# A change to a kernel

A Trainium2 kernel in raw Bass. Each change is traced through the code before it is run; then its result is given, and at the end why.

## The kernel

This version passes the check below. Parts that the changes do not touch are left out, as marked.

~~~python
def build(nc, io, out):
    import concourse.bass as bass
    from concourse import mybir
    from collections import namedtuple
    from contextlib import ExitStack
    F32, F16, BF16, U32, I32 = mybir.dt.float32, mybir.dt.float16, mybir.dt.bfloat16, mybir.dt.uint32, mybir.dt.int32
    ALU = mybir.AluOpType
    ACT = mybir.ActivationFunctionType
    X = mybir.AxisListType.X
    P = 128
    B, N, D = io["x"].shape
    TOK = B * N
    NT = TOK // P
    TPB = N // P
    J = 4
    G = NT // J
    GW = J * P
    KD = D // P
    EPS = 1e-5
# ... lines 20 to 38 left out
    with stack:
        xres = sb("xres", [P, NT, D])
        x0res = sb("x0res", [P, NT, D])
        ident = sb("ident", [P, P])
        eps = sb("eps", [P, 1])
        power = sb("power", [P, 2 * J])
        gate = sb("gate", [P, 4])
# ... lines 46 to 54 left out
        def ln_vector(e, s, n, src, dst, out=None):
            for j in range(J):
                e.bn_stats(stats[:, j, :], src(j)).then_inc(s.ln_stats, 1)
            wait_apart(e, s.ln_stats, 1 + n * J + J)
            for j in range(J):
                e.bn_aggr(moments[:, j, :], stats[:, j, :]).then_inc(s.ln_moments, 1)
# ... lines 61 to 64 left out
            for j in range(J):
                e.tensor_scalar(dst(j), src(j), moments[:, j, 0:1], rstd[:, j:j + 1],
                                ALU.subtract, ALU.mult).then_inc(out or s.ln_out, 1)
# ... lines 68 to 71 left out
        with nc.Block() as block:
            @block.sync
            def _(sp):
                for q in range(4):
                    sp.dma_start(xres[:, q * J:(q + 1) * J, :],
                                 io["x"].rearrange("b (t p) c -> p (b t) c", p=P)[:, q * J:(q + 1) * J, :]).then_inc(s.x_in, 16)
                sp.dma_start(gate[:, 0:2], rows(io["g_xattn"])).then_inc(s.gates_in, 16)
                sp.dma_start(gate[:, 2:4], rows(io["g_ffn"])).then_inc(s.gates_in, 16)
                sp.wait_ge(s.x_in, 1 + 64)
            @block.gpsimd
            def _(pool):
                pool.memset(ident[:], 0.0).then_inc(s.zeroed, 1)
                wait_apart(pool, s.zeroed, 1 + 1)
                pool.affine_select(out=ident[:], in_=ident[:], compare_op=ALU.not_equal, fill=1.0,
                                   base=0, pattern=[[-1, P]], channel_multiplier=1).then_inc(s.ident_done, 1)
                pool.memset(eps[:], EPS).then_inc(s.eps_done, 1)
                pool.memset(power[:], -0.5).then_inc(s.eps_done, 1)
            @block.scalar
            def _(act):
                act.wait_ge(s.gates_in, 1 + 32)
                act.activation(gate[:], gate[:], ACT.Tanh).then_inc(s.tanh_done, 1)
# ... lines 93 to 105 left out
        def tail_weights(phase, name, c, width=P):
# ... lines 107 to 113 left out
            ng = sb(phase + "ng", [P, D], F32, c)
            nb = sb(phase + "nb", [P, D], F32, c)
            b2 = sb(phase + "b2", [P, FC], F32, c)
            aff = sb(phase + "aff", [P, 2, KD], F32, c)
            def ahead(sp, sem):
# ... lines 119 to 123 left out
                sp.dma_start(ng[:], rows(io["L0_xattn_ln2_g"])).then_inc(sem, 16)
                sp.dma_start(nb[:], rows(io["L0_xattn_ln2_b"])).then_inc(sem, 16)
# ... lines 126 to 130 left out
            return (w1, w2, w3, b1, b3, ng, nb, b2, aff), ahead
# ... lines 132 to 180 left out
        with ExitStack() as c:
# ... lines 182 to 194 left out
            s = signals("a1p", LN + " w_in aff_in scaled x0_done z_done zT_done affine_done "
# ... lines 196 to 203 left out
            with nc.Block() as block:
# ... lines 205 to 226 left out
                def _(dve):
                    def first(g):
                        dve.wait_ge(s.ln_out, 1 + g * 12)
                        dve.wait_ge(s.zT_done, 1 + g)
                        ln_vector(dve, s, g * 3, lambda j: xres[:, g * J + j, :], lambda j: h[:, j, :])
# ... lines 232 to 234 left out
                    def step(b, gg, more):
# ... lines 236 to 238 left out
                        ln_vector(dve, s, g * 3 + 2, lambda j: x0res[:, g * J + j, :], lambda j: h[:, j, :])
# ... lines 240 to 242 left out
                        for n in range(8):
                            t, m = n // 4, n % 4
                            dve.wait_ge(s.hi_done, 1 + g * 8 + n + 1)
                            dve.scalar_tensor_tensor(out=parts[:, t, 1, m, :], in0=pps[n % 6][:],
                                                     scalar=SCALE1 if t == 0 else 1.0, in1=parts[:, t, 0, m, :],
                                                     op0=ALU.mult, op1=ALU.subtract).then_inc(s.proj_free_dve, 1)
# ... lines 249 to 254 left out
                def _(pool):
                    wait_apart(pool, s.aff_in, 1 + 96)
                    with pool.Fori(0, B, 1) as b:
                        for gg in range(G // B):
                            g = b * (G // B) + gg
                            for j in range(J):
                                wait_apart(pool, s.ln_out, 1 + g * 12 + 5 + j)
                                pool.tensor_tensor(z[:, j, :], z[:, j, :], ln1g[:], ALU.mult).then_inc(s.scaled, 1)
                                wait_apart(pool, s.scaled, 1 + g * J + j + 1)
                                pool.tensor_tensor(x0res[:, g * J + j, :], z[:, j, :], ln1b[:], ALU.add).then_inc(s.x0_done, 1)
# ... lines 265 to 321 left out
        with ExitStack() as c:
# ... lines 323 to 327 left out
            after = sb("after", [P, P], F32, c)
# ... lines 329 to 351 left out
            with nc.Block() as block:
# ... lines 353 to 416 left out
                def _(dve):
# ... lines 418 to 434 left out
                    def output(tile):
# ... lines 436 to 438 left out
                        dve.tensor_tensor(ores[:, quad, i * P:(i + 1) * P], slots[home(tile)][:, 512:512 + P], rT[:, tile % 2, :],
                                          ALU.mult).then_inc(s.out_done, 1)
# ... lines 441 to 483 left out
                def _(pool):
                    pool.memset(after[:], 0.0).then_inc(s.cleared, 1)
                    pool.wait_ge(s.cleared, 1)
                    pool.affine_select(out=after[:], in_=after[:], compare_op=ALU.is_ge, fill=1.0,
                                       base=0, pattern=[[1, P]], channel_multiplier=-1).then_inc(s.after_ready, 1)
                    pool.wait_ge(s.after_ready, 1)
                    for n in range(UNITS):
# ... lines 491 to 500 left out
                        pool.tensor_tensor(blk, blk, after[:], ALU.mult).then_inc(s.masked, 1)
# ... lines 502 to 505 left out
        def attention_tail(phase, weights, out_T, finish):
            w1, w2, w3, b1, b3, ng, nb, b2, aff = weights
            FC = w3.shape[1]
            OC = HD // P
            with ExitStack() as c:
# ... lines 511 to 518 left out
                stat2 = sb(phase + "st2", [P, J, 6], F32, c)
                mom1 = sb(phase + "mo1", [P, J, 2], F32, c)
                mom2 = sb(phase + "mo2", [P, J, 2], F32, c)
                var = sb(phase + "var", [P, 2, J], F32, c)
                rs1 = sb(phase + "rs1", [P, J], F32, c)
                rs2 = sb(phase + "rs2", [P, J], F32, c)
                tps = [ps(f"{phase}tps{i}", [P, GW], c) for i in range(4)]
                p1 = [ps(f"{phase}p1{i}", [P, 2, D], c) for i in range(2)]
                p3 = [ps(f"{phase}p3{i}", [P, 2, D], c) for i in range(2)]
                s = signals(phase, "@base_done @p1_done @x1_done @stats1 @moments1 @var1 @rstd1 @z_done @z_turned @zT_done "
                            "@h_done @gelu_done @sum1 @sum2 @p3_done @y_done @gated @stats2 @moments2 @var2 @rstd2 @scaled @x_out")
                with nc.Block() as block:
                    @block.gpsimd
                    def _(pool):
                        def base(g):
                            if g > 0:
                                pool.wait_ge(s.x1_done, g * 2)
                            for j in range(J):
                                pool.tensor_tensor(xb[:, j, :], x0res[:, g * J + j, :], b1[:], ALU.add).then_inc(s.base_done, 1)
                        def inverse1(g):
                            pool.wait_ge(s.moments1, g * J + J)
                            pool.tensor_scalar(var[:, 0, :], mom1[:, :, 1], EPS, None, ALU.add).then_inc(s.var1, 1)
                            pool.wait_ge(s.var1, g + 1)
                            if g > 0:
                                pool.wait_ge(s.z_done, g * J)
                            pool.tensor_tensor(rs1[:], var[:, 0, :], power[:, 0:J], ALU.pow).then_inc(s.rstd1, 1)
                        def sums(g):
                            pool.wait_ge(s.x1_done, g * 2 + 2)
                            if g > 0:
                                pool.wait_ge(s.y_done, g * 2)
                            for j in range(J):
                                pool.tensor_tensor(x1c[:, j, :], x1[:, j, :], x0res[:, g * J + j, :], ALU.add).then_inc(s.sum1, 1)
# ... lines 551 to 577 stand in the diff
                                                  ALU.add).then_inc(s.x1_done, 1)
                            for j in range(J):
                                dve.wait_ge(s.x1_done, g * 2 + j // 2 + 1)
                                dve.bn_stats(stat1[:, j, :], x1[:, j, :]).then_inc(s.stats1, 1)
                            for j in range(J):
                                dve.wait_ge(s.stats1, g * J + j + 1)
                                dve.bn_aggr(mom1[:, j, :], stat1[:, j, :]).then_inc(s.moments1, 1)
                            dve.wait_ge(s.rstd1, g + 1)
                            if g > 0:
                                dve.wait_ge(s.z_turned, g * KD)
                            for j in range(J):
                                dve.tensor_scalar(z[:, j, :], x1[:, j, :], mom1[:, j, 0:1], rs1[:, j:j + 1],
                                                  ALU.subtract, ALU.mult).then_inc(s.z_done, 1)
                        def result(g):
                            dve.wait_ge(s.sum2, g * J + J)
# ... lines 593 to 637 stand in the diff
                            if g > 0:
                                act.wait_ge(s.h_done, g * FC)
                            for k in range(KD):
                                act.wait_ge(s.z_turned, g * KD + k + 1)
                                act.activation(zT[:, k, :], tps[k][:], ACT.Identity, bias=aff[:, 1, k:k + 1],
                                               scale=aff[:, 0, k:k + 1]).then_inc(s.zT_done, 1)
                            if g > 0:
                                act.wait_ge(s.p3_done, g * J)
                            for f in range(FC):
                                act.wait_ge(s.h_done, g * FC + f + 1)
                                act.activation(hT[:, f, :], tps[2 + f % 2][:], ACT.Gelu,
                                               bias=b2[:, f:f + 1]).then_inc(s.gelu_done, 1)
# ... lines 650 to 658 stand in the diff
                                mm.then_inc(s.p1_done, 1)
                        def turn_z(g):
                            pe.wait_ge(s.z_done, g * J + J)
                            if g > 0:
                                pe.wait_ge(s.zT_done, g * KD)
                            for k in range(KD):
                                for j in range(J):
                                    mm = pe.transpose(tps[k][:, j * P:(j + 1) * P], z[:, j, k * P:(k + 1) * P], ident[:])
                                mm.then_inc(s.z_turned, 1)
                        def hidden(g):
                            pe.wait_ge(s.zT_done, g * KD + KD)
                            for f in range(FC):
                                if g * FC + f >= 2:
                                    pe.wait_ge(s.gelu_done, g * FC + f - 1)
                                for k in range(KD):
                                    mm = pe.matmul(tps[2 + f % 2][:], w2[:, k, f * P:(f + 1) * P], zT[:, k, :],
                                                   start=(k == 0), stop=(k == KD - 1))
                                mm.then_inc(s.h_done, 1)
                        def project3(g, j):
                            if j == 0:
                                pe.wait_ge(s.gelu_done, g * FC + FC)
                            if g > 0 and j % 2 == 0:
                                pe.wait_ge(s.y_done, g * 2 - 1 + j // 2)
                            for f in range(FC):
                                mm = pe.matmul(p3[j // 2][:, j % 2, :], hT[:, f, j * P:(j + 1) * P], w3[:, f, :],
# ... lines 684 to 694 stand in the diff
                                    turn_z(g + 1)
                release(s)
        attention_tail("t1", t1_weights, lambda t, m: ores[:, t // TPB * MC + m, t % TPB * P:(t % TPB + 1) * P], "norm")
        t1ctx.close()
        def cross_attention(phase, H, DK, src, res, weights, affine, biases, scale, ahead):
            W = H * DK
            MC = W // P
            HQ = P // DK
            NW = HQ * CT
            NP2 = H // 2
            WIDE = 2 * DK
            NC = P // WIDE
            LEAD_X, LEAD_Q, LEAD_S = 10, 6, 2
            y, wq, wk, wv, aff, yaff, bq, bk, bv = weights
            with ExitStack() as c:
                yst = sb(phase + "yst", [P, 6], F32, c)
                ymo = sb(phase + "ymo", [P, 2], F32, c)
                yvar = sb(phase + "yvar", [P, 1], F32, c)
                yrs = sb(phase + "yrs", [P, 1], F32, c)
                yn = sb(phase + "yn", [P, CD], F32, c)
                yT = sb(phase + "yT", [P, P], F32, c)
                ydup = sb(phase + "ydup", [P, B, 2, CT], F32, c)
                hmask = sb(phase + "hmask", [P, HQ], F32, c)
                vmask = sb(phase + "vmask", [P, 2], F32, c)
                ones = sb(phase + "ones", [P, 2, DK], F32, c)
# ... lines 720 to 740 left out
                s = signals(phase, "@next_in @filled @cut @masks_done @y_stats @y_moments @y_var @y_rstd @y_done @y_turned "
                            "@yT_done @ydup_done @kv_made @kT_done @v_done @k_built @v_built @x_stats @x_moments @x_var "
                            "@x_rstd @z_done @z_turned @xT_done @q_done @qT_done @scores @max_done @prob_ready @exp_done "
# ... lines 744 to 751 left out
                with nc.Block() as block:
# ... lines 753 to 756 left out
                    def _(pool):
# ... lines 758 to 760 left out
                        def inverse_deviation(t):
                            pool.wait_ge(s.x_moments, t + 1)
                            r = t % AHEAD
                            pool.tensor_scalar(xvar[:, r:r + 1], xmo[:, r, 1:2], EPS, None, ALU.add).then_inc(s.x_var, 1)
                            pool.wait_ge(s.x_var, t + 1)
                            if t >= AHEAD:
                                pool.wait_ge(s.z_done, t - AHEAD + 1)
                            pool.tensor_tensor(xrs[:, r:r + 1], xvar[:, r:r + 1], power[:, 0:1], ALU.pow).then_inc(s.x_rstd, 1)
                        inverse_deviation(0)
                        if affine:
                            pool.wait_ge(s.y_moments, 1)
                            pool.tensor_scalar(yvar[:], ymo[:, 1:2], EPS, None, ALU.add).then_inc(s.y_var, 1)
                            pool.wait_ge(s.y_var, 1)
                            pool.tensor_tensor(yrs[:], yvar[:], power[:, 0:1], ALU.pow).then_inc(s.y_rstd, 1)
                        for t in range(1, 4):
                            inverse_deviation(t)
                        for mask, width, n in ((hmask, DK, HQ), (vmask, CT, 2)):
                            pool.affine_select(out=mask[:], in_=mask[:], compare_op=ALU.is_ge, fill=0.0, base=0,
                                               pattern=[[-width, n]], channel_multiplier=1).then_inc(s.cut, 1)
                        pool.wait_ge(s.cut, 2)
                        for mask, width, n in ((hmask, DK, HQ), (vmask, CT, 2)):
                            pool.affine_select(out=mask[:], in_=mask[:], compare_op=ALU.is_ge, fill=0.0, base=width - 1,
# ... lines 783 to 788 left out
                        for b in range(B):
                            pool.tensor_tensor(vblk[:, b, :, :, :],
                                               v[:, b, :].rearrange("p (r q d) -> p r q d", r=NP2, q=2),
                                               vmask[:].unsqueeze(1).unsqueeze(3).to_broadcast([P, NP2, 2, DK]),
                                               ALU.mult).then_inc(s.v_built, 1)
# ... lines 794 to 796 left out
                    def _(dve):
                        def y_norm():
                            dve.bn_stats(yst[:], y[:]).then_inc(s.y_stats, 1)
                            dve.wait_ge(s.y_stats, 1)
                            dve.bn_aggr(ymo[:], yst[:]).then_inc(s.y_moments, 1)
                        def y_apply():
                            dve.wait_ge(s.y_rstd, 1)
                            dve.tensor_scalar(yn[:], y[:], ymo[:, 0:1], yrs[:, 0:1], ALU.subtract, ALU.mult).then_inc(s.y_done, 1)
# ... lines 805 to 808 left out
                        def blocks():
                            dve.wait_ge(s.kv_made, 1)
                            for b, bank in enumerate((ops, dps)):
                                if biases:
                                    dve.tensor_tensor(v[:, b, :], bank[:, 0:W], bv[:], ALU.add).then_inc(s.v_done, 1)
# ... lines 814 to 817 left out
                            for b in range(B):
                                for m in range(MC):
                                    dve.tensor_tensor(kblk[:, b, m, :, :],
                                                      kT[:, m, b * CT:(b + 1) * CT].unsqueeze(1).to_broadcast([P, HQ, CT]),
                                                      hmask[:].unsqueeze(2).to_broadcast([P, HQ, CT]), ALU.mult).then_inc(s.k_built, 1)
                        def statistics(t):
                            r = t % AHEAD
                            dve.bn_stats(xst[:, r, :], src(t)).then_inc(s.x_stats, 1)
                            dve.wait_ge(s.x_stats, t + 1)
                            dve.bn_aggr(xmo[:, r, :], xst[:, r, :]).then_inc(s.x_moments, 1)
                        def normalise(t):
# ... lines 829 to 832 left out
                            dve.tensor_scalar(z[:, t % 2, :], src(t), xmo[:, r, 0:1], xrs[:, r:r + 1],
                                              ALU.subtract, ALU.mult).then_inc(s.z_done, 1)
                        def top(t):
# ... lines 836 to 841 left out
                            dve.tensor_tensor(prob[:, t % 2, :].rearrange("p (h t) -> p h t", h=H),
                                              sps[t % 2][:].rearrange("p (h t) -> p h t", h=H),
                                              nmax[:, t % 2, :].unsqueeze(2).to_broadcast([P, H, CT]),
                                              ALU.add).then_inc(s.prob_ready, 1)
                        def outputs(t):
# ... lines 847 to 850 left out
                            dve.tensor_tensor(res[:, t // TPB * MC:(t // TPB + 1) * MC, at:at + P],
                                              ops[:, 0:MC * P].rearrange("p (m t) -> p m t", m=MC),
                                              rinv[:].rearrange("p (m t) -> p m t", m=MC), ALU.mult).then_inc(s.out_done, 1)
# ... lines 854 to 932 left out
                    def _(pe):
                        def turn_y():
                            if affine:
                                pe.wait_ge(s.y_done, 1)
# ... lines 937 to 951 left out
                        def turn_z(t):
                            pe.wait_ge(s.z_done, t + 1)
# ... lines 954 to 1012 left out
        cross_attention("x2", H1, D1, lambda t: x0res[:, t, :], ores, x2_weights, True, None, SCALE1, t2_ahead)
        attention_tail("t2", t2_weights, lambda t, m: ores[:, t // TPB * MC + m, t % TPB * P:(t % TPB + 1) * P], "gate")
# ... lines 1015 to 1018 left out
        HL, DL = INNER3 // 3 // io["L0_ffn_q_scale"].shape[1], io["L0_ffn_q_scale"].shape[1]
# ... lines 1020 to 1023 left out
        def local_attention(l, ahead):
# ... lines 1025 to 1029 left out
            with ExitStack() as c:
# ... lines 1031 to 1041 left out
                norm = sb(ph + "nm", [P, 2 * HL], F32, c)
# ... lines 1043 to 1072 left out
                with nc.Block() as block:
# ... lines 1074 to 1083 left out
                    def _(pool):
# ... lines 1085 to 1091 left out
                        pool.affine_select(out=maskf[:, 1, 0, :], in_=maskf[:, 1, 0, :], compare_op=ALU.is_ge, fill=NEG,
                                           base=0, pattern=[[1, P]], channel_multiplier=-1).then_inc(s.built2, 1)
                        for w in range(2):
                            pool.affine_select(out=maskf[:, w, 1, :], in_=maskf[:, w, 1, :], compare_op=ALU.is_ge, fill=NEG,
                                               base=0, pattern=[[-1, P]], channel_multiplier=1).then_inc(s.built2, 1)
# ... lines 1097 to 1101 left out
                        if l == 0:
# ... lines 1103 to 1105 left out
                            pool.affine_select(out=shift[:], in_=shift[:], compare_op=ALU.not_equal, fill=1.0,
                                               base=1, pattern=[[-1, P]], channel_multiplier=1).then_inc(s.shift_done, 1)
                            pool.affine_select(out=carry[:, 0:1], in_=carry[:, 0:1], compare_op=ALU.not_equal, fill=1.0,
                                               base=1 - P, pattern=[[-1, 1]], channel_multiplier=1).then_inc(s.shift_done, 1)
# ... lines 1110 to 1115 left out
                        def sines(t):
# ... lines 1117 to 1119 left out
                            for q in range(2):
                                for a in range(2):
                                    pool.tensor_tensor(qs[:, q * HL:(q + 1) * HL, a * 32:(a + 1) * 32],
                                                       qn[:, q * HL:(q + 1) * HL, (1 - a) * 32:(2 - a) * 32],
                                                       sinr[:, t % TPB, q, a * 32:(a + 1) * 32].unsqueeze(1).to_broadcast([P, HL, 32]),
                                                       ALU.mult).then_inc(s.sin_done, 1)
# ... lines 1126 to 1131 left out
                    def _(dve):
                        dve.wait_ge(s.tab_in, 64)
                        for n in range(2):
                            dve.tensor_tensor(cosr[:, :, n, :], cosr[:, :, n, :],
                                              scl[:, n, :].unsqueeze(1).to_broadcast([P, TPB, DL]), ALU.mult).then_inc(s.tab1, 1)
                            for a in range(2):
                                dve.tensor_tensor(sinr[:, :, n, a * 32:(a + 1) * 32], sinr[:, :, n, a * 32:(a + 1) * 32],
                                                  scl[:, n, (1 - a) * 32:(2 - a) * 32].unsqueeze(1).to_broadcast([P, TPB, 32]),
                                                  ALU.mult).then_inc(s.tab1, 1)
# ... lines 1141 to 1156 left out
                        def rotary_sum(t):
# ... lines 1158 to 1161 left out
                            dve.tensor_tensor(qr[:], qc[:], qs[:], ALU.add).then_inc(s.rotated, 1)
                        def outputs(t):
# ... lines 1164 to 1167 left out
                            dve.tensor_tensor(oT[:], bv[:], rT[:], ALU.mult).then_inc(s.o_done, 1)
                        def squares_sum(t):
# ... lines 1170 to 1172 left out
                            dve.tensor_reduce(ssum[:], sq[:].rearrange("p (h d) -> p h d", d=DL), X, ALU.add).then_inc(s.ssum_done, 1)
# ... lines 1174 to 1179 left out
                        def normalise(t):
                            dve.wait_ge(s.norm_done, t + 1)
                            dve.tensor_scalar(rnorm[:], norm[:], 1e-12, None, ALU.max).then_inc(s.clipped, 1)
# ... lines 1183 to 1187 left out
                            dve.tensor_tensor(qn[:], bqk[:].rearrange("p (h d) -> p h d", d=DL),
                                              rnorm[:].unsqueeze(2).to_broadcast([P, 2 * HL, DL]), ALU.mult).then_inc(s.normed, 1)
                        def cosines(t):
                            dve.wait_ge(s.normed, t + 1)
                            dve.tensor_tensor(qc[:].rearrange("p (q h) d -> p q h d", q=2),
                                              qn[:].rearrange("p (q h) d -> p q h d", q=2),
                                              cosr[:, t % TPB, :, :].unsqueeze(2).to_broadcast([P, 2, HL, DL]),
                                              ALU.mult).then_inc(s.cos_done, 1)
                        def residual(t):
                            dve.wait_ge(s.wo_done, t + 1)
                            dve.tensor_tensor(x0res[:, t, :], bz[:, 0:D], x0res[:, t, :], ALU.add).then_inc(s.x_done, 1)
# ... lines 1199 to 1220 left out
                    def _(act):
# ... lines 1222 to 1232 left out
                        def norms(t):
# ... lines 1234 to 1240 left out
                            act.activation(norm[:], ssum[:], ACT.Sqrt).then_inc(s.norm_done, 1)
# ... lines 1242 to 1275 left out
                    def _(pe):
# ... lines 1277 to 1289 left out
                        def turn_x(t):
# ... lines 1291 to 1294 left out
                            for k in range(KD):
                                mm = pe.transpose(bz[:, k * P:(k + 1) * P], x0res[:, t, k * P:(k + 1) * P], ident[:])
# ... lines 1297 to 1413 left out
        def gated_ffn(l, weights):
# ... lines 1415 to 1418 left out
            with ExitStack() as c:
                pair = sb(ph + "pair", [P, J, 2, 6], F32, c)
                mom = sb(ph + "mom", [P, J, 2], F32, c)
                var = sb(ph + "var", [P, J], F32, c)
# ... lines 1423 to 1432 left out
                s = signals(ph, "@late_done @stats @moments @var_done @rstd_done @z_done @z_turned @zT_done @ag_done @gelu_done "
                            "@h_done @base_done @p3_done @x_done @gated")
                with nc.Block() as block:
                    @block.gpsimd
                    def _(pool):
                        def base(g):
                            if g > 0:
                                pool.wait_ge(s.x_done, g * 2)
                            for j in range(J):
                                pool.tensor_tensor(xb[:, j, :], x0res[:, g * J + j, :], b2[:], ALU.add).then_inc(s.base_done, 1)
                        def inverse_deviation(g):
                            pool.wait_ge(s.moments, g * J + J)
                            pool.tensor_scalar(var[:], mom[:, :, 1], EPS, None, ALU.add).then_inc(s.var_done, 1)
                            pool.wait_ge(s.var_done, g + 1)
                            pool.tensor_tensor(rs[:], var[:], power[:, 0:J], ALU.pow).then_inc(s.rstd_done, 1)
                        inverse_deviation(0)
                        for g in range(G):
                            base(g)
# ... lines 1451 to 1453 left out
                    def _(dve):
                        def statistics(g):
                            if g > 0:
                                dve.wait_ge(s.z_done, g * J)
                            for j in range(J):
                                dve.bn_stats(pair[:, j, 0, :], x0res[:, g * J + j, 0:HALF]).then_inc(s.stats, 1)
                            dve.wait_ge(s.late_done, g + 1)
                            for j in range(J):
                                dve.bn_stats(pair[:, j, 1, :], tps[0][:, j * P:(j + 1) * P]).then_inc(s.stats, 1)
                            for j in range(J):
                                dve.wait_ge(s.stats, g * 2 * J + J + j + 1)
                                dve.bn_aggr(mom[:, j, :], pair[:, j, :, :].rearrange("p a s -> p (a s)")).then_inc(s.moments, 1)
                        def normalise(g):
# ... lines 1467 to 1469 left out
                            for j in range(J):
                                dve.tensor_scalar(z[:, j, 0:HALF], x0res[:, g * J + j, 0:HALF], mom[:, j, 0:1], rs[:, j:j + 1],
                                                  ALU.subtract, ALU.mult)
                                dve.tensor_scalar(z[:, j, HALF:D], tps[0][:, j * P:(j + 1) * P], mom[:, j, 0:1], rs[:, j:j + 1],
                                                  ALU.subtract, ALU.mult).then_inc(s.z_done, 1)
                        def gated_product(g, f):
# ... lines 1476 to 1479 left out
                            dve.scalar_tensor_tensor(out=hT[0:n, f, :], in0=pa[f % 2][0:n, :], scalar=b1[0:n, 0, f:f + 1],
                                                     in1=gl[0:n, f % 2, :], op0=ALU.add, op1=ALU.mult).then_inc(s.h_done, 1)
                        def residual(g):
                            dve.wait_ge(s.base_done, g * J + J)
                            for q in range(2):
                                t = g * J + 2 * q
                                dve.wait_ge(s.p3_done, g * J + 2 * q + 2)
                                dve.tensor_tensor(x0res[:, t:t + 2, :], p3[q][:], xb[:, 2 * q:2 * q + 2, :], ALU.add).then_inc(s.x_done, 1)
                            if l == DEPTH - 1:
                                dve.wait_ge(s.x_done, g * 2 + 2)
                                for t in range(g * J, g * J + J):
                                    dve.scalar_tensor_tensor(out=xres[:, t, :], in0=x0res[:, t, :], scalar=gate[:, 2:3],
                                                             in1=xres[:, t, :], op0=ALU.mult, op1=ALU.add).then_inc(s.gated, 1)
# ... lines 1493 to 1517 left out
                    def _(pe):
                        def late(g):
                            if g > 0:
                                pe.wait_ge(s.zT_done, g * KD)
                            for j in range(J):
                                t = g * J + j
                                inner = t % TPB > 0
                                mm = pe.matmul(tps[0][:, j * P:(j + 1) * P], shift[:], x0res[:, t, HALF:D], start=True, stop=not inner)
                                if inner:
                                    mm = pe.matmul(tps[0][:, j * P:(j + 1) * P], carry[:], x0res[:, t - 1, HALF:D], start=False, stop=True)
                            mm.then_inc(s.late_done, 1)
                        def turn(g):
                            pe.wait_ge(s.z_done, g * J + J)
# ... lines 1531 to 1600 left out
        cross_attention("x3", H3, D3, lambda t: xres[:, t, :], ores, x3_weights, False, biases3, D3 ** -0.5, router_ahead)
# ... lines 1602 to 1604 left out
        AROW = D + 1
# ... lines 1606 to 1615 left out
        with ExitStack() as c:
# ... lines 1617 to 1619 left out
            var = sb("r_var", [P, J], F32, c)
# ... lines 1621 to 1661 left out
            sums = p1[0][:, 0, 0:3]
# ... lines 1663 to 1668 left out
            with nc.Block() as block:
# ... lines 1670 to 1689 left out
                def _(pool):
                    def base(g):
                        for j in range(J):
                            pool.tensor_tensor(xres[:, g * J + j, :], xres[:, g * J + j, :], gbo[:], ALU.add).then_inc(s.base_done, 1)
                    def coefficients(g):
                        pool.wait_ge(s.moments, g * J + J)
                        pool.tensor_scalar(var[:], mom[:, g % 2, :, 1], EPS, None, ALU.add).then_inc(s.var_done, 1)
                        pool.wait_ge(s.var_done, g + 1)
                        pool.tensor_tensor(rstd1[:], var[:], power[:, 0:J], ALU.pow).then_inc(s.rstd_done, 1)
                        pool.wait_ge(s.rstd_done, g + 1)
                        pool.tensor_tensor(share[:], mom[:, g % 2, :, 1], rstd1[:], ALU.mult).then_inc(s.ratio1, 1)
                        pool.wait_ge(s.ratio1, g + 1)
                        pool.tensor_tensor(share[:], share[:], rstd1[:], ALU.mult).then_inc(s.ratio2, 1)
                        pool.wait_ge(s.ratio2, g + 1)
                        pool.tensor_scalar(share[:], share[:], EPS, None, ALU.add).then_inc(s.ratio_eps, 1)
                        pool.wait_ge(s.ratio_eps, g + 1)
                        pool.tensor_tensor(rrms[:], share[:], power[:, 0:J], ALU.pow).then_inc(s.rrms_done, 1)
# ... lines 1707 to 1709 left out
                        pool.tensor_tensor(coef[:, g % 2, :], rstd1[:], rrms[:], ALU.mult).then_inc(s.coef_done, 1)
                    pool.wait_ge(s.gbo_done, 1)
                    base(0)
# ... lines 1713 to 1715 left out
                    base(1)
                    for g in range(G):
                        coefficients(g)
                        if g + 2 < G:
                            base(g + 2)
                @block.vector
                def _(dve):
                    def advance(g):
                        for j in range(J):
# ... lines 1725 to 1727 left out
                            dve.scalar_tensor_tensor(out=xres[:, t, :], in0=p1[g % 2 * 2 + j // 2][:, j % 2, :], scalar=gate[:, 1:2],
                                                     in1=xres[:, t, :], op0=ALU.mult, op1=ALU.add).then_inc(s.x_done, 1)
                        for j in range(J):
                            dve.wait_ge(s.x_done, g * J + j + 1)
                            dve.bn_stats(stat[:, j, :], xres[:, g * J + j, :]).then_inc(s.stats, 1)
                        if g >= 2:
                            dve.wait_ge(s.coef_done, g - 1)
                        for j in range(J):
                            dve.wait_ge(s.stats, g * J + j + 1)
                            dve.bn_aggr(mom[:, g % 2, j, :], stat[:, j, :]).then_inc(s.moments, 1)
                        if g >= 2:
                            dve.wait_ge(s.row_done, (g - 1) * J)
                        for j in range(J):
                            dve.wait_ge(s.moments, g * J + j + 1)
                            dve.scalar_tensor_tensor(out=h[:, g % 2, j, :], in0=xres[:, g * J + j, :], scalar=mom[:, g % 2, j, 0:1],
                                                     in1=nw[:], op0=ALU.subtract, op1=ALU.mult).then_inc(s.h_done, 1)
                    def shift(g):
# ... lines 1745 to 1749 left out
                        dve.tensor_tensor(ex[:], plg[:], top[:].unsqueeze(2).to_broadcast([P, J, E]), ALU.add).then_inc(s.shifted, 1)
                    def share_out(g):
                        dve.wait_ge(s.exp_done, g + 1)
                        dve.tensor_reduce(den[:], ex[:], X, ALU.add).then_inc(s.den_done, 1)
# ... lines 1754 to 1759 left out
                        dve.tensor_tensor(row[:, g % 2, :, D:ROW].rearrange("p (h q) e -> p q h e", h=2),
                                          ex[:].rearrange("p (q h) e -> p q h e", h=2),
                                          rden[:].rearrange("p (q h) -> p q h", h=2).unsqueeze(3).to_broadcast([P, 2, 2, E]),
                                          ALU.mult).then_inc(s.probs_done, 1)
                    dve.tensor_scalar(gbo[:], bo[:], gate[:, 1:2], None, ALU.mult).then_inc(s.gbo_done, 1)
# ... lines 1765 to 1772 left out
                    for r in range(CAP // 8):
                        e8 = slice(r * 8, r * 8 + 8)
# ... lines 1775 to 1817 left out
                    dve.tensor_reduce(cnt[:], over[:], X, ALU.add).then_inc(s.counted, 1)
                    dve.tensor_copy(place[:], where8[:]).then_inc(s.placed, 1)
                    dve.wait_ge(s.counted, 1)
                    dve.tensor_tensor(eq[:], cnt[:, 1:2], cnt[:, 0:1], ALU.subtract).then_inc(s.eq_done, 1)
                    dve.wait_ge(s.summed, 1)
                    dve.tensor_scalar(room[:], sums[:, 2:3], -1.0, float(CAP), ALU.mult, ALU.add).then_inc(s.room_done, 1)
                    dve.tensor_copy(below[:], sums[:, 0:2]).then_inc(s.ahead_done, 1)
                    dve.wait_ge(s.ahead_done, 1)
                    dve.tensor_tensor(ahead[:], below[:, 1:2], below[:, 0:1], ALU.subtract).then_inc(s.ahead_done, 1)
                    dve.wait_ge(s.room_done, 1)
                    dve.wait_ge(s.ahead_done, 2)
                    dve.scalar_tensor_tensor(out=first[:], in0=ahead[:], scalar=room[:, 0:1], in1=below[:, 0:1],
                                             op0=ALU.min, op1=ALU.add).then_inc(s.first_done, 1)
                    dve.scalar_tensor_tensor(out=left[:], in0=ahead[:], scalar=-1.0, in1=room[:], op0=ALU.mult, op1=ALU.add).then_inc(s.left_done, 1)
# ... lines 1832 to 1835 left out
                    def rest(n):
                        k = 6 - n
                        dve.wait_ge(s.bits_done, n + 1)
                        dve.scalar_tensor_tensor(out=first[:], in0=bits[:, k:k + 1], scalar=-float(1 << k), in1=first[:],
                                                 op0=ALU.mult, op1=ALU.add).then_inc(s.rest_done, 1)
# ... lines 1841 to 1847 left out
                    dve.tensor_tensor(mine[:], cnt[:, 0:1], take[:], ALU.add).then_inc(s.mine_done, 1)
# ... lines 1849 to 1854 left out
                    dve.scalar_tensor_tensor(out=lane[0][:, H:], in0=place[:], scalar=pick[:, 3 * P + E:3 * P + E + 1], in1=used[:],
                                             op0=ALU.add, op1=ALU.mult).then_inc(s.laned, 1)
                    for n in range(7):
# ... lines 1858 to 1863 left out
                        dve.tensor_tensor(moved[:], a[:, H - sh:H - sh + CAP], a[:, H:], ALU.subtract).then_inc(s.moved_done, 1)
# ... lines 1865 to 1869 left out
                        dve.scalar_tensor_tensor(out=b[:, H:], in0=moved[:], scalar=bits[:, k:k + 1], in1=a[:, H:],
                                                 op0=ALU.mult, op1=ALU.add).then_inc(s.laned, 1)
# ... lines 1872 to 1874 left out
                def _(act):
# ... lines 1876 to 1889 left out
                    def biased(g):
                        act.wait_ge(s.lgT_done, g + 1)
                        q = slice(32 * g, 32 * g + 32)
# ... lines 1893 to 1904 left out
                def _(pe):
# ... lines 1906 to 1932 left out
                    def turn_logits(g):
# ... lines 1934 to 1936 left out
                        q = slice(32 * g, 32 * g + 32)
# ... lines 1938 to 1957 left out
        with ExitStack() as c:
# ... lines 1959 to 1962 left out
            gated = sb("gated", [P, 2, AROW], F32, c)
# ... lines 1964 to 1970 left out
            with nc.Block() as block:
# ... lines 1972 to 1979 left out
                def _(pool):
# ... lines 1981 to 1983 left out
                    for e in range(E):
# ... lines 1985 to 1987 left out
                        pool.indirect_dma_start(out=mixed, out_offset=bass.IndirectOffsetOnAxis(ap=idxT[:, e:e + 1], axis=0),
                                                in_=gated[:, e % 2, :], in_offset=None, compute_op=ALU.add).then_inc(s.added, 16)
                    pool.wait_ge(s.added, 16 * E)
                @block.vector
                def _(dve):
# ... lines 1993 to 1997 left out
                    def weigh(e):
# ... lines 1999 to 2001 left out
                        dve.tensor_copy(gated[:, e % 2, D:AROW], xe[:, e, D + e:D + e + 1]).then_inc(s.gate_done, 1)
                        dve.wait_ge(s.fc2_done, e + 1)
                        dve.tensor_tensor(gated[:, e % 2, 0:D], by[e % 2][:], b2e[:, e, :], ALU.add).then_inc(s.biased, 1)
                        dve.wait_ge(s.biased, e + 1)
                        dve.tensor_scalar(gated[:, e % 2, 0:D], gated[:, e % 2, 0:D], xe[:, e, D + e:D + e + 1], None,
                                          ALU.mult).then_inc(s.weighted, 1)
# ... lines 2008 to 2061 left out
        with ExitStack() as c:
# ... lines 2063 to 2066 left out
            s = signals("f", "in0 in1 in2 in3 none_done total_done inverse_done coef_done x_done x_out")
            got = (s.in0, s.in1, s.in2, s.in3)
            with nc.Block() as block:
                @block.sync
                def _(sp):
# ... lines 2072 to 2074 left out
                    for g in range(G):
                        sp.wait_ge(s.x_done, 1 + g * J + J)
                        sp.dma_start(out.rearrange("b (t p) c -> p (b t) c", p=P)[:, g * J:(g + 1) * J, :],
                                     fin[:, g * J:(g + 1) * J, :]).then_inc(s.x_out, 16)
                    sp.wait_ge(s.x_out, 1 + 16 * G)
# ... lines 2080 to 2101 left out
def shape_constants(tokens=1024, dim=64, window=128):
# ... lines 2103 to 2107 left out
    base = ((half + np.float32(0.4 * dim)) / np.float32(1.4 * dim)).astype(np.float32)
    power = (t - tokens // 2) / np.float32(window // 2)
# ... lines 2110 to 2112 left out
    two = lambda a, b: np.concatenate([a, b], axis=-1)
# ... lines 2114 to 2121 left out
    before = same & (seg[:, None] < seg[None, :])
# ... lines 2123 to 2151 left out
    out = nc.dram_tensor("x_out", inputs["x"].shape, mybir.dt.float32, kind="ExternalOutput").ap()
    build(nc, io, out)
    return run(nc, [arrays], core_ids=[0]).results[0]["x_out"]
~~~

## The check

Each version is built for the chip and then run in the instruction-level simulator with its race detector on. The run must end, and the outputs must be finite and agree with the reference within bounds. A version can fail by a data race, a semaphore race, a deadlock, NaN or inf, wrong values, a read of memory that it has not written, or a refusal by the build. The simulator fills memory that was never written with NaN and refuses most reads of bytes that still belong to an earlier tile.

## Change 1, to the kernel above

~~~diff
--- before.py
+++ after.py
@@ -551,27 +551,34 @@
                             for j in range(J):
                                 pool.wait_ge(s.sum1, g * J + j + 1)
                                 pool.tensor_tensor(x1c[:, j, :], x1c[:, j, :], b3[:], ALU.add).then_inc(s.sum2, 1)
-                        def inverse2(g):
-                            pool.wait_ge(s.moments2, g * J + J)
-                            pool.tensor_scalar(var[:, 1, :], mom2[:, :, 1], EPS, None, ALU.add).then_inc(s.var2, 1)
-                            pool.wait_ge(s.var2, g + 1)
+                        def inverse2(g, q):
+                            two = slice(2 * q, 2 * q + 2)
+                            pool.wait_ge(s.moments2, g * J + 2 * q + 2)
+                            pool.tensor_scalar(var[:, 1, two], mom2[:, two, 1], EPS, None, ALU.add).then_inc(s.var2, 1)
+                            pool.wait_ge(s.var2, g * 2 + q + 1)
                             if g > 0:
-                                pool.wait_ge(s.x_out, g * J)
-                            pool.tensor_tensor(rs2[:], var[:, 1, :], power[:, 0:J], ALU.pow).then_inc(s.rstd2, 1)
-                        base(0)
-                        inverse1(0)
+                                pool.wait_ge(s.x_out, (g - 1) * J + 2 * q + 2)
+                            pool.tensor_tensor(rs2[:, two], var[:, 1, two], power[:, 0:2], ALU.pow).then_inc(s.rstd2, 1)
+                        for g in range(2):
+                            base(g)
+                            inverse1(g)
+                            if g == 0:
+                                sums(0)
                         for g in range(G):
-                            sums(g)
+                            for q in range(2):
+                                inverse2(g, q)
                             if g + 1 < G:
-                                base(g + 1)
-                                inverse1(g + 1)
-                            inverse2(g)
+                                sums(g + 1)
+                            if g + 2 < G:
+                                base(g + 2)
+                                inverse1(g + 2)
                     @block.vector
                     def _(dve):
                         def hidden_input(g):
                             dve.wait_ge(s.base_done, g * J + J)
                             if g > 0:
                                 dve.wait_ge(s.sum1, g * J)
+                                dve.wait_ge(s.z_done, g * J)
                             for q in range(2):
                                 dve.wait_ge(s.p1_done, g * J + 2 * q + 2)
                                 dve.tensor_tensor(x1[:, 2 * q:2 * q + 2, :], p1[q][:], xb[:, 2 * q:2 * q + 2, :],
@@ -593,45 +600,46 @@
                             if g > 0:
                                 dve.wait_ge(s.x_out, g * J)
                             for q in range(2):
+                                two = range(2 * q, 2 * q + 2)
                                 dve.wait_ge(s.p3_done, g * J + 2 * q + 2)
                                 dve.tensor_tensor(y[:, 2 * q:2 * q + 2, :], p3[q][:], x1c[:, 2 * q:2 * q + 2, :],
                                                   ALU.add).then_inc(s.y_done, 1)
-                            if finish == "gate":
-                                for j in range(J):
+                                dve.wait_ge(s.y_done, g * 2 + q + 1)
+                                if finish == "gate":
+                                    for j in two:
+                                        t = g * J + j
+                                        dve.scalar_tensor_tensor(out=xres[:, t, :], in0=y[:, j, :], scalar=gate[:, 0:1],
+                                                                 in1=xres[:, t, :], op0=ALU.mult, op1=ALU.add).then_inc(s.gated, 1)
+                                for j in two:
+                                    if finish == "gate":
+                                        dve.wait_ge(s.gated, g * J + j + 1)
+                                        dve.bn_stats(stat2[:, j, :], xres[:, g * J + j, :]).then_inc(s.stats2, 1)
+                                    else:
+                                        dve.bn_stats(stat2[:, j, :], y[:, j, :]).then_inc(s.stats2, 1)
+                                for j in two:
+                                    dve.wait_ge(s.stats2, g * J + j + 1)
+                                    dve.bn_aggr(mom2[:, j, :], stat2[:, j, :]).then_inc(s.moments2, 1)
+                                if finish == "norm":
+                                    dve.wait_ge(s.moments2, g * J + 2 * q + 2)
+                                    for j in two:
+                                        dve.scalar_tensor_tensor(out=y[:, j, :], in0=y[:, j, :], scalar=mom2[:, j, 0:1], in1=ng[:],
+                                                                 op0=ALU.subtract, op1=ALU.mult).then_inc(s.scaled, 1)
+                                dve.wait_ge(s.rstd2, g * 2 + q + 1)
+                                for j in two:
                                     t = g * J + j
-                                    dve.wait_ge(s.y_done, g * 2 + j // 2 + 1)
-                                    dve.scalar_tensor_tensor(out=xres[:, t, :], in0=y[:, j, :], scalar=gate[:, 0:1],
-                                                             in1=xres[:, t, :], op0=ALU.mult, op1=ALU.add).then_inc(s.gated, 1)
-                            for j in range(J):
-                                if finish == "gate":
-                                    dve.wait_ge(s.gated, g * J + j + 1)
-                                    dve.bn_stats(stat2[:, j, :], xres[:, g * J + j, :]).then_inc(s.stats2, 1)
-                                else:
-                                    dve.wait_ge(s.y_done, g * 2 + j // 2 + 1)
-                                    dve.bn_stats(stat2[:, j, :], y[:, j, :]).then_inc(s.stats2, 1)
-                            for j in range(J):
-                                dve.wait_ge(s.stats2, g * J + j + 1)
-                                dve.bn_aggr(mom2[:, j, :], stat2[:, j, :]).then_inc(s.moments2, 1)
-                            dve.wait_ge(s.moments2, g * J + J)
-                            if finish == "norm":
-                                for j in range(J):
-                                    dve.scalar_tensor_tensor(out=y[:, j, :], in0=y[:, j, :], scalar=mom2[:, j, 0:1], in1=ng[:],
-                                                             op0=ALU.subtract, op1=ALU.mult).then_inc(s.scaled, 1)
-                            dve.wait_ge(s.rstd2, g + 1)
-                            for j in range(J):
-                                t = g * J + j
-                                if finish == "norm":
-                                    dve.wait_ge(s.scaled, g * J + j + 1)
-                                    dve.scalar_tensor_tensor(out=x0res[:, t, :], in0=y[:, j, :], scalar=rs2[:, j:j + 1], in1=nb[:],
-                                                             op0=ALU.mult, op1=ALU.add).then_inc(s.x_out, 1)
-                                else:
-                                    dve.tensor_scalar(x0res[:, t, :], xres[:, t, :], mom2[:, j, 0:1], rs2[:, j:j + 1],
-                                                      ALU.subtract, ALU.mult).then_inc(s.x_out, 1)
+                                    if finish == "norm":
+                                        dve.wait_ge(s.scaled, g * J + j + 1)
+                                        dve.scalar_tensor_tensor(out=x0res[:, t, :], in0=y[:, j, :], scalar=rs2[:, j:j + 1], in1=nb[:],
+                                                                 op0=ALU.mult, op1=ALU.add).then_inc(s.x_out, 1)
+                                    else:
+                                        dve.tensor_scalar(x0res[:, t, :], xres[:, t, :], mom2[:, j, 0:1], rs2[:, j:j + 1],
+                                                          ALU.subtract, ALU.mult).then_inc(s.x_out, 1)
                         hidden_input(0)
+                        hidden_input(1)
                         for g in range(G):
-                            if g + 1 < G:
-                                hidden_input(g + 1)
                             result(g)
+                            if g + 2 < G:
+                                hidden_input(g + 2)
                     @block.scalar
                     def _(act):
                         for g in range(G):
@@ -650,9 +658,9 @@
                     @block.tensor
                     def _(pe):
                         def project1(g):
-                            if g > 0:
-                                pe.wait_ge(s.x1_done, g * 2)
                             for j in range(J):
+                                if g > 0 and j % 2 == 0:
+                                    pe.wait_ge(s.x1_done, g * 2 - 1 + j // 2)
                                 for m in range(OC):
                                     mm = pe.matmul(p1[j // 2][:, j % 2, :], out_T(g * J + j, m), w1[:, m, :],
                                                    start=(m == 0), stop=(m == OC - 1))
@@ -684,11 +692,12 @@
                                                start=(f == 0), stop=(f == FC - 1))
                             mm.then_inc(s.p3_done, 1)
                         project1(0)
+                        project1(1)
                         turn_z(0)
                         for g in range(G):
                             hidden(g)
-                            if g + 1 < G:
-                                project1(g + 1)
+                            if g + 2 < G:
+                                project1(g + 2)
                             for j in range(J):
                                 project3(g, j)
                                 if j == J - 2 and g + 1 < G:
~~~

### Trace

1. Hunks, in order.
 - Pool: `inverse2(g)` becomes `inverse2(g, q)` on column pairs of `var[:, 1]`, `mom2` and `rs2`, so `var2` and `rstd2` now count two per group. The Pool order becomes base(0), inverse1(0), sums(0), base(1), inverse1(1), then per g: inverse2(g,0), inverse2(g,1), sums(g+1), base(g+2), inverse1(g+2).
 - Vector, `hidden_input`: a new `z_done >= g*J` wait before `x1` is rewritten.
 - Vector, `result`: statistics, scaling and output move inside the q loop (y, stat2, mom2, xres, x0res). The driver becomes hidden_input(0), hidden_input(1), then result(g), hidden_input(g+2).
 - TensorE: `project1` waits on `x1_done` per bank pair, and runs two groups ahead.

2. Sizes. J = 4. `biased` slices 32 partitions per group, which suggests G = 4; the inputs' shapes are not printed. The passing code calls `base(0)` and `base(1)` in the router without a guard, so G >= 2 holds for the unguarded `hidden_input(1)`. `tps` fills four banks of 512 fp32, and `p1` and `p3` have four tiles of `[P, 2, D]`. With D = 256 each is exactly one bank, eight in all. No allocation changes.

3. Does the start order deadlock? TensorE runs project1(0), and j=0 has no wait. Vector hidden_input(0) needs base_done 4 and p1_done 2 then 4, so x1_done reaches 2. Its moments1 = 4 lets Pool's inverse1(0) give rstd1 = 1, and z_done reaches 4. Pool's sums(0) needs x1_done 2, giving sum1 = 4 and sum2 = 4. base(1) needs x1_done 2, giving base_done 8. project1(1) needs x1_done >= 1 at j=0 and >= 2 at j=2. turn_z(0) then needs z_done 4. Vector hidden_input(1) needs base_done 8, sum1 4, z_done 4, p1_done 6 and 8. Its rstd1 >= 2 comes from inverse1(1), which needs moments1 8 and z_done 4. Its z_turned >= KD comes from turn_z(0), which stands after project1(1), and that needs nothing later. The start runs through.

4. Trip g = 0. TensorE's hidden(0) needs zT_done KD from ScalarE. project1(2) needs x1_done 3 and 4, which hidden_input(1) posts before any result. project3(0, 0..2) follows, then turn_z(1) with z_done 8 (hidden_input(1)) and zT_done KD, then project3(0,3). Vector result(0) has sum2 4, and p3_done 2 comes before turn_z(1). It posts moments2 = 2. Pool, past inverse1(1), answers in inverse2(0,0): var2 1, rstd2 1. Vector waits `g * 2 + q + 1` = 1. For q=1: p3_done 4, moments2 4, var2 2, rstd2 2. The counts agree.

5. Middle trip. Pool then runs sums(1): x1_done 4, y_done 2. base(2) needs x1_done 4, and inverse1(2) needs moments1 12. Vector hidden_input(2) needs base_done 12, sum1 8, z_done 8, p1_done 10 and 12, rstd1 3, and z_turned 2*KD from turn_z(1). All come from work already ahead. TensorE g=1: project1(3) needs x1_done 5 and 6, from hidden_input(2), which follows result(0), whose p3 work was issued in g=0. project3(1,0) needs y_done 1 and turn_z(2) needs z_done 12. hidden_input(3) needs z_turned 3*KD, from turn_z(2) within trip 1.

6. Last trips with G = 4. At g=2 Pool runs inverse2(2,*) and sums(3), with no base(4). At g=3 only inverse2(3,*) remains. TensorE's g=2 runs turn_z(3), needing z_done 16 from hidden_input(3), issued after result(1). Nothing waits on a dropped call, so no cycle appears.

7. Is `x1` overwritten under a reader? The old project1(g+1) stood after turn_z(g), whose z_done wait covered the normalising read of `x1` through p1_done. project1 now runs earlier, so that cover is gone. The added `dve.wait_ge(s.z_done, g * J)` replaces it. The Pool read is covered by `sum1 >= g*J`. The bn_stats reads precede moments1, hence rstd1 and z_done. The same z_done wait covers the old `mom1` readers; Pool's `mom1` read precedes rstd1, which Vector already waited for.

8. `rs1`, `z` and `xb`: inverse1(g) waits z_done g*J before rewriting `rs1`. The z write waits z_turned g*KD. base(g) waits x1_done g*2, so every read of `xb` for g-1 is complete. `var[:, 0]` is rewritten only after moments1 of a later group, which Vector posts after having waited for the earlier rstd1.

9. PSUM. project1(2) at j=0 writes p1[0] while Vector may still read p1[1]. The PSUM page puts collisions at bank and quadrant. p1[0] and p1[1] are separate tiles, each a full bank. x1_done >= 2g-1+j//2 is exactly the read of that bank for group g-1 (g=2: 3 for p1[0], 4 for p1[1]). Two columns of one bank are written by successive completed accumulation groups, so the second `start` loses nothing. p3 and tps keep their old waits.

10. `x1c` is rewritten by sums(g+1). It waits y_done (g+1)*2, after both reads in result(g). result(g) writes x0res of group g only, after sum2 shows that sums(g) finished reading; sums(g+1) and base(g+2) read other groups.

11. The pairs in `result`, norm. y_done g*2+q+1 precedes bn_stats; stats2 precedes bn_aggr; moments2 precedes the in-place scaling of y, and so implies the bn_stats read is done. `scaled` precedes the output. y for the next group waits x_out g*J.

12. Gate. The explicit moments2 wait is gone there, yet the output reads `mom2`. The Vector page warns that program order alone does not make such a read safe. `dve.wait_ge(s.rstd2, g * 2 + q + 1)` stands before it, and Pool posts that only after moments2 g*J+2q+2, so the order is carried. The `gated` waits cover xres before bn_stats.

13. `rs2` and `var[:, 1]` reuse. Output order is q0 then q1, so x_out (g-1)*J+2q+2 means that pair was read. The earlier pow's read of `var` posted rstd2, which Vector saw before posting later moments2. `power[:, 0:2]` lies in a tile 2J wide. Pool operands all sit in SBUF, and two-column slices are legal. Each changed semaphore has one incrementing engine with ordered posts. `release` and `signals` bodies are left out; nothing printed ties them to a final count.

14. Weighing. The riskiest change is rewriting `x1` with project1 two groups ahead, closed by `dve.wait_ge(s.z_done, g * J)`. Next is the gate path's read of mom2, closed through rstd2. No fault was met, so the forecast is that the version passes.

Verdict before the run: it passes the check (chance of passing: 93 in 100).

### Result

The version passed the check. It also gave the right result on a Trainium2 chip.

## Why change 1 passed

A near version failed with a data race:

~~~text
RaceCondition: Single-core race (core 0)
WRITE(t1x1) without proper synchronization with prior op READ(t1x1) which is DVE instruction #791, but this WRITE is only synchronized with DVE instructions through #790.
Prior Instruction I-9349 : DVE TensorScalarPtr wait:S[t1_rstd1]>=1 out=[dt.float32@t1z_set:[[1024, 128], [1, 256]]] in=[dt.float32@t1x1_set:[[1024, 128], [1, 256]], dt.float32@t1mo1_set:[[8, 128], [1, 1]], dt.float32@t1rs1_set:[[4, 128], [1, 1]]] op0=AluOpType.subtract reverse0=False op1=AluOpType.mult reverse1=False apply_transpose=False is_tensor_scalar_addr=False is_scalar_tensor_tensor=False is_tensor_tensor_scan=False negate_second_output=False  update:S[t1_z_done]++1
[cut]
~~~

From that version to this one:

~~~diff
--- before.py
+++ after.py
@@ -579,4 +579,5 @@
                             if g > 0:
                                 dve.wait_ge(s.sum1, g * J)
+                                dve.wait_ge(s.z_done, g * J)
                             for q in range(2):
                                 dve.wait_ge(s.p1_done, g * J + 2 * q + 2)
~~~

`x1` is one buffer that every group overwrites, and its last reader on the Vector engine is the normalising `dve.tensor_scalar(z[:, j, :], x1[:, j, :], ...)`. In the earlier order `project1(g + 1)` stood after `turn_z(g)`, whose `pe.wait_ge(s.z_done, g * J + J)` carried that read through `p1_done` to the next write of `x1`.

The change issues `project1(1)` before `turn_z(0)`, so `p1_done` carries it no longer. At g = 1 the wait `sum1 >= g * J` proves Pool's read, but not the normalising reads. The line that replaces the lost cover is `dve.wait_ge(s.z_done, g * J)`: at g = 1 it asks for 4, all four normalising reads of group 0.

The near version lacks only that line. Its message names a write of `t1x1` synchronised through DVE #790, against a read by #791. That read is a TensorScalarPtr waiting on `t1_rstd1` >= 1 and updating `t1_z_done`, so it is in `hidden_input(0)`. The writer is not printed; it is likely the `x1` addition in `hidden_input(1)`.

The rule is that the checker wants a wait or an explicit drain even between two Vector instructions, when one overwrites what the other reads. The chip run covers this version; no chip run of the near version is shown.

The trace in hindsight. Step 7 decided it: it saw that the early `project1` loses the cover of `turn_z` and named the `z_done` wait that restores it, the one line the near version lacks. Recounted: `project1(2)` waits for `x1_done` 3 and 4, `project1(3)` for 5 and 6, and `inverse2(0, 0)` and `inverse2(0, 1)` bring `rstd2` to 1 and 2.

Step 2 took G = 4 as suggested, not printed; the message's 1024 elements per partition for `t1x1`, over J = 4, confirm D = 256. Step 13 left `release` and `signals` unseen. The pass settles those doubts for this input, along with the missing explicit `moments2` wait on the gate path in step 12, which `rstd2` carries.

To carry over. When a producer such as `project1` is issued a group earlier, list which reads of the reused buffer its old position ordered through its semaphore. For each one the new position no longer covers, look for a wait on that read's own completion count before the next write.
